# A change to a kernel

A Trainium2 kernel in raw Bass. Each change is traced through the code before it is run; then its result is given, and at the end why.

## The inputs

From the reference program:

~~~python
kernel_name = 'mk_seq_preln_d1_jaxref_r8_72a439'
_drawn_inputs = setup_inputs
def setup_inputs(seed: int=0):
    np.random.seed(seed)
    _w = jnp.asarray
    def _L0_attn_setup():
        import jax, jax.numpy as jnp
        import numpy as np
        B, N, D = (4, 512, 128)
        H, F = (16, 128)
        HD = D // H
        key = jax.random.key(seed)
        k1, k2, k3, k4, k5 = jax.random.split(key, 5)
        x = jax.random.normal(k1, (B, N, D), dtype=jnp.float32)
        W_qkv = jax.random.normal(k2, (3 * D, D), dtype=jnp.float32) * np.sqrt(2.0 / D)
        proj = jax.random.normal(k3, (H, HD, F), dtype=jnp.float32) / np.sqrt(HD)
        W_out = jax.random.normal(k4, (D, D), dtype=jnp.float32) * np.sqrt(2.0 / D)
        b_out = jnp.zeros((D,), dtype=jnp.float32)
        return {'x': x, 'W_qkv': W_qkv, 'proj': proj, 'W_out': W_out, 'b_out': b_out}
    _L0_attn_in = _L0_attn_setup()
    def _L0_ffn_setup():
        import jax, jax.numpy as jnp
        import numpy as np
        EMBED_DIM = 128
        HIDDEN_DIM = 512
        NUM_EXPERTS = 8
        TOP_K = 2
        key = jax.random.key(seed)
        ks = jax.random.split(key, 4)
        std1 = float(np.sqrt(2.0 / EMBED_DIM))
        std2 = float(np.sqrt(2.0 / HIDDEN_DIM))
        x = jax.random.normal(ks[0], (1, 256, EMBED_DIM), dtype=jnp.float32)
        w_router = jax.random.normal(ks[1], (EMBED_DIM, NUM_EXPERTS), dtype=jnp.float32) * 0.02
        w1 = jax.random.normal(ks[2], (NUM_EXPERTS, EMBED_DIM, HIDDEN_DIM), dtype=jnp.float32) * std1
        b1 = jnp.zeros((NUM_EXPERTS, HIDDEN_DIM), dtype=jnp.float32)
        w2 = jax.random.normal(ks[3], (NUM_EXPERTS, HIDDEN_DIM, EMBED_DIM), dtype=jnp.float32) * std2
        b2 = jnp.zeros((NUM_EXPERTS, EMBED_DIM), dtype=jnp.float32)
        return {'x': x, 'w_router': w_router, 'w1': w1, 'b1': b1, 'w2': w2, 'b2': b2}
    _L0_ffn_in = _L0_ffn_setup()
    _d = {'L0_attn_x': _L0_attn_in['x'], 'L0_attn_W_qkv': _L0_attn_in['W_qkv'], 'L0_attn_proj': _L0_attn_in['proj'], 'L0_attn_W_out': _L0_attn_in['W_out'], 'L0_attn_b_out': _L0_attn_in['b_out'], 'L0_ffn_w_router': _L0_ffn_in['w_router'], 'L0_ffn_w1': _L0_ffn_in['w1'], 'L0_ffn_b1': _L0_ffn_in['b1'], 'L0_ffn_w2': _L0_ffn_in['w2'], 'L0_ffn_b2': _L0_ffn_in['b2']}
    _x0 = _d['L0_attn_x']
    _d['L0_attn_x'] = jax.random.normal(jax.random.fold_in(jax.random.key(seed), 1), (8, 256, 128), dtype=_x0.dtype)
    del _x0
    return _d
def setup_inputs(seed=0):
    import zlib
    import numpy as np
    out = dict(_drawn_inputs(seed))
    spreads = {'L0_attn_b_out': (0.0, 0.1), 'L0_ffn_b1': (0.0, 0.377), 'L0_ffn_b2': (0.0, 0.378)}
    factors = {}
    for name, (base, spread) in spreads.items():
        noise = np.random.default_rng([zlib.crc32(name.encode()), seed]).standard_normal(out[name].shape)
        drawn = base * np.exp(spread * noise) if base else spread * noise
        out[name] = jnp.asarray(drawn.astype(out[name].dtype))
    for name, factor in factors.items():
        out[name] = (out[name] * factor).astype(out[name].dtype)
    return out
~~~

## The kernel

This version passes the check below. Parts that the changes do not touch are left out, as marked.

~~~python
import math
from contextlib import ExitStack
import concourse.bass as bass
from concourse import mybir
F32 = mybir.dt.float32
F32R = mybir.dt.float32r
BF16 = mybir.dt.bfloat16
U32 = mybir.dt.uint32
I32 = mybir.dt.int32
ALU = mybir.AluOpType
ACT = mybir.ActivationFunctionType
AX = mybir.AxisListType
P = 128
D = 128
B, N = 8, 256
T = B * N // P
TPB = N // P
# ... lines 18 to 24 left out
SLOT = 16
CH = 4
TC = T // CH
E, HID = 8, 512
C = HID // P
# ... lines 30 to 35 stand in the diff
BT = 256
CAP = T * P + BT
NB = 23
EARLY = 5
NSMALL = 4
NBIG = NB - NSMALL - EARLY
ER = 3
TRASH = E * CAP
XG_ROWS = TRASH + BT
# ... lines 45 to 53 left out
CV = dict(expert=(0, E), base=(E, 2 * E), thr=(2 * E, 3 * E), one=(3 * E, 4 * E), full=(4 * E, 5 * E),
          following=(5 * E, 6 * E), half=(6 * E, 7 * E), blk=(7 * E, 7 * E + NB), blkrow=(7 * E + NB, 7 * E + 2 * NB))
CV_COLS = 7 * E + 2 * NB
def build(nc, x, wqkvT, proj3, woT, bout, wr, wcat, b1, b2, ident, upper, cvec, dest, xg, y2, out):
    with ExitStack() as ctx:
        def sb(name, shape, dt=F32):
            return ctx.enter_context(nc.sbuf_tensor(name, shape, dt))
        def ps(name, shape):
            return ctx.enter_context(nc.psum_tensor(name, shape, F32))
        def sem(name):
            return ctx.enter_context(nc.semaphore(name))
# ... lines 65 to 70 left out
        w_raw = sb("w_raw", [P, 2, 2, HID])
        w1 = sb("w1", [P, E, 2, HID], F32R)
        w2 = sb("w2", [P, E, C, 2, D], F32R)
        b1_s = sb("b1_s", [P, E, C])
        b2_s = sb("b2_s", [E, D])
# ... lines 76 to 81 stand in the diff
        half_neg = sb("half_neg", [P, TC])
        warm = sb("warm", [P, 1])
        x_all = sb("x_all", [P, T, D])
        stats = sb("stats", [P, T, 6])
        mv = sb("mv", [P, T, 2])
# ... lines 87 to 90 left out
        v_z = sb("v_z", [P, 2, TPB, H, 2 * SLOT])
# ... lines 92 to 97 left out
        rden = sb("rden", [P, TPB * H])
        attn = sb("attn", [P, TPB, D])
        attnT = sb("attnT", [D, N])
        stats2 = sb("stats2", [P, 2, TPB, 6])
        mv2 = sb("mv2", [P, 2, TPB, 2])
        rstd2 = sb("rstd2", [P, 2, TPB])
        xn2 = sb("xn2", [P, 2, 2, RT, ROW])
# ... lines 105 to 109 left out
        top8 = sb("top8", [P, T, 8])
        etop = sb("etop", [P, T, 2])
        topi = sb("topi", [P, T, 8], U32)
        topf = sb("topf", [P, T, 2])
        chosen = sb("chosen", [P, T, 2, E])
# ... lines 115 to 121 stand in the diff
        nblk = sb("nblk", [P, E])
        nfloor = sb("nfloor", [P, E])
        early_n = sb("early_n", [P, E])
        odd = sb("odd", [P, E])
        odd_upto = sb("odd_upto", [P, E])
# ... lines 127 to 138 left out
        rowi = sb("rowi", [P, NB], I32)
# ... lines 140 to 147 left out
        w1_f = w1[:].bitcast(F32)
        spare = w_raw[:].rearrange("p a b n -> p (a b n)")
# ... lines 150 to 164 left out
        b1_e = of_spare((NB - EARLY) * C * E).rearrange("p (k c e) -> p k c e", c=C, e=E)
# ... lines 166 to 168 left out
        w2_v = w2[:].rearrange("p e c h d -> p e c (h d)")
# ... lines 170 to 181 left out
        x_b = x_all[:].rearrange("p (b j) d -> p b (j d)", j=TPB)
        def gel_of(ring, k, a):
            return ring[k % GS][:, a, :].rearrange("p (c n) -> p c n", c=2)[:, :, 0:halves(k) * P]
        def cvec_of(name):
            return cv[:, CV[name][0]:CV[name][1]]
# ... lines 187 to 190 left out
        x_ps = ps("x_ps", [P, 512])
# ... lines 192 to 194 left out
        rank_ps = x_ps[:, T * E:2 * T * E].rearrange("p (t e) -> p t e", e=E)
        count_ps = [x_ps[:, 2 * T * E + E * i:2 * T * E + E * (i + 1)] for i in range(2)]
# ... lines 197 to 200 left out
        w_in = [sem("w_in_even"), sem("w_in_odd")]
# ... lines 202 to 242 left out
        l2_mv = sem("l2_mv")
        l2_veps = sem("l2_veps")
        l2_rstd = sem("l2_rstd")
        l2_xn = sem("l2_xn")
        xn2T_ps = sem("xn2T_ps")
# ... lines 248 to 253 stand in the diff
        shifted = sem("shifted")
        topped = sem("topped")
        lexp_done = sem("lexp_done")
        mask_done = sem("mask_done")
        rank_mm = sem("rank_mm")
        rank_done = sem("rank_done")
        pos_done = sem("pos_done")
        gates_done = sem("gates_done")
        run_done = sem("run_done")
# ... lines 263 to 265 left out
        sent = [sem(f"sent_{r}") for r in range(NR)]
        count_mm = sem("count_mm")
        counted = sem("counted")
# ... lines 269 to 302 left out
        def tiles_of(r):
            return r * RT, (r + 1) * RT
        block = ctx.enter_context(nc.Block())
        @block.sync
        def _(sp):
            xt = x.rearrange("(b p j) d -> p b (j d)", p=P, j=TPB)
            sp.dma_start(x_b[:, 0:TC // TPB, :], xt[:, 0:TC // TPB, :]).then_inc(x_in[0], 16)
            sp.dma_start(ident_s[:], ident).then_inc(first_in, 16)
            sp.dma_start(wqkvT_s[:], wqkvT).then_inc(first_in, 16)
            sp.dma_start(x_b[:, TC // TPB:TC, :], xt[:, TC // TPB:TC, :]).then_inc(x_in[1], 16)
# ... lines 313 to 319 stand in the diff
                k = b % 2
                for g in range(G):
                    there = stack_first[g] if b == 0 else stack_in[k]
                    rows = slice(32 * g, 32 * g + 32)
# ... lines 324 to 334 left out
            sp.dma_start(xg[TRASH:TRASH + BT, :].rearrange("(p j) w -> p j w", j=2), fill[:]).then_inc(filled, 16)
            sp.wait_ge(hi_done, 1)
            sp.wait_ge(lo_done, 1)
            stack_batch(0)
            stack_batch(1)
            for b in range(2, B):
                sp.wait_ge(feat_mm, (b - 1) * U)
# ... lines 342 to 349 stand in the diff
            sp.wait_ge(vz_done, 2 * B)
            def w1_of(k):
                s = k % WS
                if k >= WS:
                    sp.wait_ge(hid_mm, C * (k - WS + 1))
# ... lines 355 to 385 stand in the diff
                    rows_of(k + 1)
            for s in range(YS):
                sp.wait_ge(y_sent[s], sent_upto(s, NB))
            yv = y2.rearrange("(p g c t) d -> p g (c t d)", p=P, g=NG, c=2)
            ov = out.rearrange("(b p j) d -> p b (j d)", p=P, j=TPB)
            for g in range(NG):
                sp.dma_start(y_in[:, g, :, :].rearrange("p c n -> p (c n)"), yv[:, g, :]).then_inc(y_back[g], 16)
            for g in range(NG):
                sp.wait_ge(res_done, g + 1)
                per = TG // TPB
# ... lines 396 to 398 left out
        def _(pool):
            pool.memset(half_neg[:], -0.5).then_inc(pool_set, 1)
# ... lines 401 to 406 left out
            for c in range(CH):
                ts = slice(c * TC, (c + 1) * TC)
                pool.wait_ge(ln_mv, TC * (c + 1))
                pool.tensor_scalar(rstd[:, ts], mv[:, ts, 1], EPS, None, ALU.add).then_inc(ln_veps, 1)
                pool.wait_ge(ln_veps, c + 1)
                pool.tensor_tensor(rstd[:, ts], rstd[:, ts], half_neg[:], ALU.pow).then_inc(ln_rstd, 1)
# ... lines 413 to 422 left out
            v_src = v_all[:].rearrange("p (b j) (s l h d) -> p b l (j s) h d", j=TPB, s=2, l=2, h=HG)
# ... lines 424 to 430 left out
            def rstd2_of(b):
                pool.wait_ge(l2_mv, 2 * b + 2)
                pool.tensor_scalar(rstd2[:, b % 2], mv2[:, b % 2, :, 1], EPS, None, ALU.add).then_inc(l2_veps, 1)
                pool.wait_ge(l2_veps, b + 1)
                pool.tensor_tensor(rstd2[:, b % 2], rstd2[:, b % 2], half_neg[:, 0:TPB], ALU.pow).then_inc(l2_rstd, 1)
            def dest_of(b):
                k, at = b // 2 % 2, TPB * (b % 2)
                if b >= 4:
                    pool.wait_ge(sent[b // 2 - 2], 32 * RT)
                for c in range(2):
                    pool.tensor_copy(xn2_u[:, k, c, at:at + TPB, D], dest_s[:, c, b * TPB:(b + 1) * TPB]).then_inc(dest_set, 1)
            def norm_of(b):
                rstd2_of(b)
                pool.wait_ge(l2_rstd, b + 1)
                k, at = b // 2 % 2, TPB * (b % 2)
                if b >= 4:
                    pool.wait_ge(xn2T_ps, b - 3)
                    pool.wait_ge(xn2_twice, b - 3)
                    pool.wait_ge(sent[b // 2 - 2], 32 * RT)
                for j in range(TPB):
                    t = b * TPB + j
                    pool.tensor_scalar(xn2[:, k, 0, at + j, 0:D], x_all[:, t, :], mv2[:, b % 2, j, 0:1], rstd2[:, b % 2, j:j + 1],
# ... lines 453 to 463 stand in the diff
                pool.wait_ge(pos_done, r + 1)
                pool.wait_ge(dest_set, 4 * (r + 1))
                if c:
                    pool.wait_ge(xn2_twice, 2 * (r + 1))
                else:
                    pool.wait_ge(l2_xn, t1)
                for t in range(t0 + lo, t0 + hi):
                    pool.indirect_dma_start(out=xg, out_offset=bass.IndirectOffsetOnAxis(posu[:, t, c:c + 1], 0),
                                            in_=xn2[:, r % 2, c, t - t0, :], in_offset=None, bounds_check=XG_ROWS - 1,
                                            oob_is_err=False).then_inc(sent[r], 16)
            v_z_of(0)
            for b in range(B):
# ... lines 476 to 478 left out
                    v_z_of(b + 1)
                if b == 0:
                    pool.wait_ge(consts_in, 16 * CONSTS)
                    pool.wait_ge(ln_xn, T)
# ... lines 483 to 506 stand in the diff
            for k in range(NB):
                s = k % YS
                pool.wait_ge(tag_done, k + 1)
                for j in range(halves(k)):
# ... lines 511 to 515 left out
        def _(dve):
# ... lines 517 to 522 left out
            def norm_of(c):
# ... lines 524 to 526 left out
                for j in range(TC):
                    t = c * TC + j
                    dve.tensor_scalar(xn[:, c % 2, j, :], x_all[:, t, :], mv[:, t, 0:1], rstd[:, t:t + 1],
                                      ALU.subtract, ALU.mult).then_inc(ln_xn, 1)
# ... lines 531 to 536 left out
            dve.memset(ones_b[:], 1.0).then_inc(ones_done, 1)
# ... lines 538 to 552 left out
            lo_of(1)
            dve.wait_ge(proj_split, 1)
            dve.tensor_tensor(proj_st[64:96, :], proj_raw[64:96, :], proj_st[64:96, :].bitcast(F32),
                              ALU.subtract).then_inc(proj_split, 1)
            lo_of(2)
# ... lines 558 to 563 stand in the diff
                for j in range(TPB):
                    dve.bn_stats(stats2[:, b % 2, j, :], x_all[:, b * TPB + j, :]).then_inc(l2_stats, 1)
            def l2_mv_of(b):
                dve.wait_ge(l2_stats, b * 2 + 2)
                for j in range(TPB):
                    dve.bn_aggr(mv2[:, b % 2, j, :], stats2[:, b % 2, j, :]).then_inc(l2_mv, 1)
            def den_of(b):
                dve.wait_ge(atok_ps, b + 1)
                dve.tensor_scalar(rden[:], by_head[:, :, HD], 1e-8, None, ALU.add).then_inc(den_done, 1)
            def rden_of(b):
                dve.wait_ge(den_done, b + 1)
                dve.reciprocal(rden[:], rden[:]).then_inc(rden_done, 1)
            def attn_of(b):
                dve.wait_ge(rden_done, b + 1)
                dve.tensor_tensor(attn[:].rearrange("p j (h d) -> p (j h) d", d=HD), by_head[:, :, 0:HD],
                                  rden[:].rearrange("p (t o) -> p t o", o=1).to_broadcast((P, TPB * H, HD)),
                                  ALU.mult).then_inc(attn_done, 1)
            def x1_of(b):
                dve.wait_ge(y_mm, b + 1)
                dve.tensor_tensor(x_b[:, b, :], mix_ps[:, 0:TPB * D], x_b[:, b, :], ALU.add).then_inc(x1_done, 1)
            steps = 0
            def link(ins):
                nonlocal steps
                steps += 1
                ins.then_inc(route, 1)
            def linked():
                dve.wait_ge(route, steps)
            def over_experts(a, n):
                return a.rearrange("p (t o) -> p t o", o=1).to_broadcast((P, n, E))
            def lmax_of(r):
                t0, t1 = tiles_of(r)
                dve.wait_ge(logit_mm, (r + 1) * RT // TPB)
                link(dve.tensor_reduce(lmax[:, t0:t1], logit_ps[:, t0:t1, :], AX.X, ALU.max))
            def shift_of(r):
                t0, t1 = tiles_of(r)
                linked()
                dve.tensor_tensor(ls[:, t0:t1, :], logit_ps[:, t0:t1, :], over_experts(lmax[:, t0:t1], RT),
                                  ALU.subtract).then_inc(shifted, 1)
            def top_of(r):
                t0, t1 = tiles_of(r)
# ... lines 604 to 607 left out
            def top_index_of(r):
                t0, t1 = tiles_of(r)
# ... lines 610 to 613 left out
            def topf_of(r):
                t0, t1 = tiles_of(r)
                linked()
                link(dve.tensor_copy(topf[:, t0:t1, :], topi[:, t0:t1, 0:2]))
            def chosen_of(r):
                t0, t1 = tiles_of(r)
                linked()
                en = cvec_of("expert").rearrange("p (o e) -> p o e", o=1).to_broadcast((P, 2 * RT, E))
                tf = topf[:, t0:t1, :].rearrange("p t (c o) -> p (t c) o", o=1).to_broadcast((P, 2 * RT, E))
                link(dve.tensor_tensor(chosen[:, t0:t1].rearrange("p t c e -> p (t c) e"), en, tf, ALU.is_equal))
            def mask_of(r):
                t0, t1 = tiles_of(r)
                linked()
                dve.tensor_tensor(mask[:, t0:t1, :], chosen[:, t0:t1, 0, :], chosen[:, t0:t1, 1, :],
                                  ALU.add).then_inc(mask_done, 1)
            def run_of(r):
                t0, t1 = tiles_of(r)
                dve.wait_ge(mask_done, r + 1)
                by_e = mask[:, t0:t1, :].rearrange("p t e -> p e t")
                link(dve.tensor_reduce(part[:], by_e, AX.X, ALU.add))
                linked()
                if r == 0:
                    dve.tensor_copy(run[:, 0, :], part[:]).then_inc(run_done, 1)
# ... lines 637 to 655 stand in the diff
                linked()
                dve.tensor_copy(posu[:, t0:t1, :], posf[:, t0:t1, :]).then_inc(pos_done, 1)
            def lsum_of(r):
                t0, t1 = tiles_of(r)
                dve.wait_ge(lexp_done, 2 * r + 2)
                link(dve.tensor_reduce(lsum[:, t0:t1], lexp[:, t0:t1, :], AX.X, ALU.add))
            def rsum_of(r):
                t0, t1 = tiles_of(r)
                linked()
                link(dve.reciprocal(lsum[:, t0:t1], lsum[:, t0:t1]))
            def gates_of(r):
                t0, t1 = tiles_of(r)
                linked()
                if r >= 2:
                    dve.wait_ge(sent[r - 2], 32 * RT)
# ... lines 671 to 677 stand in the diff
                dve.wait_ge(sent[b // 2 - 2], 32 * RT)
                for j in range(TPB):
                    t = b * TPB + j
                    dve.tensor_scalar(xn2[:, k, 0, at + j, 0:D], x_all[:, t, :], mv2[:, b % 2, j, 0:1], rstd2[:, b % 2, j:j + 1],
                                      ALU.subtract, ALU.mult).then_inc(l2_xn, 1)
            def stops(upto_e, n):
                return upto_e.rearrange("p (o e) -> p o e", o=1).to_broadcast((P, n, E))
            def numbers(n):
                return cvec_of("blk")[:, 0:n].rearrange("p (k o) -> p k o", o=1).to_broadcast((P, n, E))
            def compared(out, cnt, name, op):
                over_e = cnt.rearrange("p (e o) -> p e o", o=1).to_broadcast((P, E, E))
                steps_e = cvec_of(name).rearrange("p (o j) -> p o j", o=1).to_broadcast((P, E, E))
                return dve.tensor_tensor(out, over_e, steps_e, op)
            def early_blocks():
                n = EARLY
                dve.wait_ge(counted, 1)
                link(compared(over, early_n[:], "full", ALU.is_ge))
                linked()
                link(dve.tensor_reduce(nblk[:], over, AX.X, ALU.add))
                linked()
                link(dve.tensor_tensor_scan(upto[:], cvec_of("one"), nblk[:], 0.0, ALU.mult, ALU.add))
                linked()
                link(dve.tensor_tensor(past[:, 0:n, :], stops(upto[:], n), numbers(n), ALU.is_le))
                link(dve.scalar_tensor_tensor(out=from_row[:], in0=upto[:], scalar=-float(BT),
                                              in1=cvec_of("following"), op0=ALU.mult, op1=ALU.add))
                linked()
                link(dve.tensor_reduce(eblk[:, 0:n], past[:, 0:n, :], AX.X, ALU.add))
                link(dve.tensor_tensor(pastn[:, 0:n, :], past[:, 0:n, :], stops(from_row[:], n), ALU.mult))
                linked()
                dve.tensor_scalar(ei[:, 0:n], eblk[:, 0:n], float(E - 1), None, ALU.min).then_inc(list_done, 1)
                link(dve.tensor_reduce(first[:, 0:n], pastn[:, 0:n, :], AX.X, ALU.max))
                linked()
                link(dve.scalar_tensor_tensor(out=rowf[:, 0:n], in0=first[:, 0:n], scalar=0.0,
                                              in1=cvec_of("blkrow")[:, 0:n], op0=ALU.max, op1=ALU.add))
                linked()
                dve.tensor_scalar(rowi[:, 0:n], rowf[:, 0:n], float(TRASH), None, ALU.min).then_inc(list_done, 1)
                link(dve.tensor_scalar(taken_upto[:, 1:E + 1], upto[:], float(EARLY), None, ALU.min))
                linked()
                dve.wait_ge(taken_set, 1)
                dve.tensor_tensor(taken[:, 0:E], taken_upto[:, 1:E + 1], taken_upto[:, 0:E],
                                  ALU.subtract).then_inc(taken_set, 1)
            def last_blocks():
                n, m, at = NB - EARLY, NBIG, EARLY
                cnt = count_ps[1]
                dve.wait_ge(count_mm, 2)
                compared(over, cnt, "thr", ALU.is_gt).then_inc(counted, 1)
                compared(over_half, cnt, "half", ALU.is_gt).then_inc(counted, 1)
                dve.tensor_tensor(endi[:], cnt, cvec_of("base"), ALU.add).then_inc(ends_done, 1)
                dve.wait_ge(counted, 3)
                dve.wait_ge(taken_set, 2)
                link(dve.tensor_reduce(nblk[:], over, AX.X, ALU.add))
                link(dve.tensor_reduce(nfloor[:], over_half, AX.X, ALU.add))
                linked()
                link(dve.tensor_tensor(odd[:], nblk[:], nfloor[:], ALU.subtract))
                link(dve.tensor_tensor(nblk[:], nblk[:], taken[:, 0:E], ALU.subtract))
                linked()
                link(dve.tensor_tensor_scan(odd_upto[:], cvec_of("one"), odd[:], 0.0, ALU.mult, ALU.add))
                linked()
                link(dve.scalar_tensor_tensor(out=small[:], in0=odd_upto[:], scalar=float(NSMALL), in1=odd[:],
                                              op0=ALU.is_le, op1=ALU.mult))
                linked()
                link(dve.tensor_tensor(big[:, 0:E], nblk[:], small[:], ALU.subtract))
                link(dve.tensor_tensor_scan(small_upto[:], cvec_of("one"), small[:], 0.0, ALU.mult, ALU.add))
                linked()
                link(dve.tensor_tensor_scan(upto[:], cvec_of("one"), big[:, 0:E], 0.0, ALU.mult, ALU.add))
                link(dve.tensor_tensor(small_row[:], taken[:], big[:], ALU.add))
                link(dve.tensor_tensor(past[:, m:n, :], stops(small_upto[:], NSMALL), numbers(NSMALL), ALU.is_le))
                link(dve.tensor_scalar(first_row[:], taken[:, 0:1], float(BT), None, ALU.mult))
                linked()
                link(dve.tensor_tensor(past[:, 0:m, :], stops(upto[:], m), numbers(m), ALU.is_le))
                link(dve.tensor_tensor(from_row[:], taken[:, 1:E + 1], upto[:], ALU.subtract))
                link(dve.scalar_tensor_tensor(out=small_upto[:], in0=small_row[:, 1:E + 1], scalar=float(BT),
                                              in1=cvec_of("following"), op0=ALU.mult, op1=ALU.add))
                link(dve.tensor_scalar(small_row[:, 0:1], small_row[:, 0:1], float(BT), None, ALU.mult))
                linked()
                link(dve.scalar_tensor_tensor(out=from_row[:], in0=from_row[:], scalar=float(BT),
                                              in1=cvec_of("following"), op0=ALU.mult, op1=ALU.add))
                link(dve.tensor_tensor(pastn[:, m:n, :], past[:, m:n, :], stops(small_upto[:], NSMALL), ALU.mult))
                link(dve.tensor_reduce(eblk[:, 0:n], past[:, 0:n, :], AX.X, ALU.add))
                linked()
                link(dve.tensor_tensor(pastn[:, 0:m, :], past[:, 0:m, :], stops(from_row[:], m), ALU.mult))
                dve.tensor_scalar(ei[:, at:NB], eblk[:, 0:n], float(E - 1), None, ALU.min).then_inc(list_done, 1)
                linked()
                link(dve.tensor_reduce(first[:, 0:n], pastn[:, 0:n, :], AX.X, ALU.max))
                linked()
                link(dve.scalar_tensor_tensor(out=rowf[:, 0:m], in0=first[:, 0:m], scalar=first_row[:, 0:1],
                                              in1=cvec_of("blkrow")[:, 0:m], op0=ALU.max, op1=ALU.add))
                link(dve.tensor_scalar(rowf[:, m:n], first[:, m:n], small_row[:, 0:1], None, ALU.max))
                linked()
                dve.tensor_scalar(rowi[:, at:NB], rowf[:, 0:n], float(TRASH), None, ALU.min).then_inc(list_done, 1)
            def biases_of(full):
                n = EARLY if full else NB - EARLY
                at = 0 if full else EARLY
                dve.wait_ge(list_done, 2 if full else 4)
                mine = eblk[:, 0:n].rearrange("p (k o) -> p k o", o=1).to_broadcast((P, n, E))
                each = cvec_of("expert").rearrange("p (o e) -> p o e", o=1).to_broadcast((P, n, E))
                link(dve.tensor_tensor(is_e[:, 0:n, :], each, mine, ALU.is_equal))
                linked()
                for c in range(C):
                    b1_c = b1_s[:, :, c].rearrange("p (o e) -> p o e", o=1).to_broadcast((P, n, E))
                    link(dve.tensor_tensor(b1_e[:, 0:n, c, :], is_e[:, 0:n, :], b1_c, ALU.mult))
                linked()
# ... lines 780 to 786 stand in the diff
                    if b * U + u >= FR:
                        dve.wait_ge(feat_used, b * U + (u + 1 - FR))
                    dve.scalar_tensor_tensor(out=feats[:, u % FR, :], in0=exps[:, u % RING, :], scalar=1.0,
                                             in1=feat_ps[:, u % RING, :], op0=ALU.min, op1=ALU.max
                                             ).then_inc(feat_done, 1)
                    if b >= 2 and u == 0:
                        l2_stats_of(b - 2)
                    if b >= 2 and u == 1:
                        l2_mv_of(b - 2)
                    if b >= 1 and u == 6:
                        den_of(b - 1)
                    if b >= 1 and u == 7:
                        rden_of(b - 1)
                    if b >= 1 and u == 8:
                        attn_of(b - 1)
# ... lines 802 to 804 left out
                        behind[u]((b - 4) // 2)
                    if b >= 1 and u == 15:
                        if b == 1:
                            dve.wait_ge(xb_done, 1)
# ... lines 809 to 839 stand in the diff
            shift_of(r)
            top_of(r)
            top_index_of(r)
            topf_of(r)
            chosen_of(r)
# ... lines 845 to 851 stand in the diff
            lsum_of(r)
            rsum_of(r)
            gates_of(r)
            last_blocks()
# ... lines 856 to 879 left out
            def y_of(k):
# ... lines 881 to 884 left out
                for j in range(halves(k)):
                    dve.scalar_tensor_tensor(out=y_out[s][:, j, :], in0=y_ps[k % 2][:, j, D:2 * D],
                                             scalar=tag[:, k % MS, j, 1:2], in1=y_sum[s][:, j, :],
                                             op0=ALU.mult, op1=ALU.add).then_inc(yout_done, 1)
# ... lines 889 to 891 left out
            link(dve.tensor_tensor(gate, lexp[:], over_experts(lsum[:], T), ALU.mult))
            linked()
            dve.tensor_tensor(gate, gate, mask[:], ALU.mult).then_inc(gate_done, 1)
# ... lines 895 to 907 left out
            for g in range(NG):
                dve.wait_ge(bias_mm, g + 1)
                dve.tensor_tensor(x_g[:, g, :], feat_ps[:, g, :], x_g[:, g, :], ALU.add).then_inc(bias_done, 1)
            for g in range(NG):
                dve.wait_ge(bias_done, g + 1)
                dve.wait_ge(y_back[g], 16)
                dve.tensor_tensor(x_g[:, g, :], y_in[:, g, 0, :], x_g[:, g, :], ALU.add).then_inc(pair_done, 1)
                dve.wait_ge(pair_done, g + 1)
                dve.tensor_tensor(x_g[:, g, :], y_in[:, g, 1, :], x_g[:, g, :], ALU.add).then_inc(res_done, 1)
        @block.scalar
        def _(act):
            def xnT_of(c):
# ... lines 920 to 922 left out
                act.copy(xnT[:, c % 2, :], xnT_bank(c)[:]).then_inc(xnT_sb, 1)
            def hi_of(c):
                act.wait_ge(qk_mm, c + 1)
                act.copy(qk_hi[:, :, c * TC * P:(c + 1) * TC * P],
                         feat_ps[:, 2 * (c % 2):2 * (c % 2) + 2, :]).then_inc(hi_done, 1)
            def v_of(c):
                act.wait_ge(v_mm, c + 1)
                act.copy(v_all[:, c * TC:(c + 1) * TC, :],
# ... lines 931 to 933 left out
            act.copy(proj_st[0:KS - 1, :], proj_raw).then_inc(proj_split, 1)
# ... lines 935 to 943 left out
            def atT_of(b):
                act.wait_ge(feat_used, b * U + U)
                act.copy(atT[:], at_ps[:]).then_inc(atT_sb, 1)
            def attnT_of(b):
                act.wait_ge(attnT_ps, b + 1)
                act.copy(attnT[:], at_ps[:, 0:N]).then_inc(attnT_sb, 1)
            def xn2T_of(b):
# ... lines 951 to 953 left out
                act.copy(xn2T[:, b % 2, :], at_ps[:, N:2 * N]).then_inc(xn2T_sb, 1)
            def xn2_twice_of(b):
                k, at = b // 2 % 2, TPB * (b % 2)
                act.wait_ge(l2_xn, 2 * b + 2)
                if b >= 4:
                    act.wait_ge(sent[b // 2 - 2], 32 * RT)
                act.copy(xn2[:, k, 1, at:at + TPB, 0:D], xn2[:, k, 0, at:at + TPB, 0:D]).then_inc(xn2_twice, 1)
            def lexp_of(r):
                t0, t1 = tiles_of(r)
# ... lines 963 to 967 left out
            for b in range(B):
                k = b % 2
                for u in range(U):
# ... lines 971 to 974 left out
                        v_of(CH - 1)
                    if b >= 1 and u == 5:
                        atT_of(b - 1)
                    if b >= 2 and u == (8 if b % 2 else 10):
# ... lines 979 to 991 stand in the diff
                    if b >= 1 and u == 12:
                        attnT_of(b - 1)
                    if u == 13:
                        act.wait_ge(kvz_ps, b + 1)
                        src = kv_ps[:, 2 * F:4 * F].rearrange("p (s h l c) -> p l s h c", s=2, h=HG, l=2)
                        dst = kv_z[:].rearrange("p (s l h) c -> p l s h c", s=2, l=2)
                        for l in range(2):
                            cp = act.copy(dst[:, l, :, :, SLOT * l:SLOT * l + SLOT], src[:, l])
# ... lines 1000 to 1002 left out
            lexp_of(NR - 2)
# ... lines 1004 to 1009 left out
            lexp_of(NR - 1)
            act.activation(warm[:], half_neg[:, 0:1], ACT.Gelu_apprx_tanh)
            act.wait_ge(fill_set, 1)
            act.wait_ge(ends_done, 1)
            for e in range(E // 2):
                row = act.value_load(endi[0:1, e:e + 1], min_val=0, max_val=TRASH)
                act.dma_start(xg[bass.ds(row, BT), :].rearrange("(p j) w -> p j w", j=2), fill[:]).then_inc(filled, 16)
            def x_hi_of(k):
# ... lines 1018 to 1021 left out
                act.copy(x_hi[k % WS][:, 0:w], xT_ps[k % 2][:, 0:w]).then_inc(xhi_done, 1)
# ... lines 1023 to 1033 left out
            for k in range(NB):
                act.wait_ge(bias_set, 1 if k < EARLY else 2)
# ... lines 1036 to 1047 left out
                act.copy(gel_of(gel_hi, k, 1), gel_of(gel, k, 1)).then_inc(ghi_act, 1)
# ... lines 1049 to 1053 left out
            for g in range(NG):
                act.wait_ge(gateT_ps, g + 1)
                act.copy(gate_T[:, g, :], xT_ps[g % 2][0:E, :]).then_inc(gateT_sb, 1)
        @block.tensor
        def _(pe):
# ... lines 1059 to 1125 left out
            def atok_of(b):
                pe.wait_ge(atT_sb, b + 1)
                for j in range(TPB):
# ... lines 1129 to 1132 left out
            def attnT_of(b):
                pe.wait_ge(attn_done, b + 1)
                for j in range(TPB):
                    mm = pe.transpose(at_ps[:, j * P:(j + 1) * P], attn[:, j, :], ident_s[:])
                mm.then_inc(attnT_ps, 1)
            def y_of(b):
                pe.wait_ge(attnT_sb, b + 1)
                for j in range(TPB):
# ... lines 1141 to 1143 left out
            def xn2T_of(b):
                pe.wait_ge(l2_xn, b * 2 + 2)
                pe.wait_ge(atT_sb, b + 2 if b < B - 1 else B)
                for j in range(TPB):
                    mm = pe.transpose(at_ps[:, N + j * P:N + (j + 1) * P], xn2[:, b // 2 % 2, 0, TPB * (b % 2) + j, 0:D],
                                      ident_s[:])
                mm.then_inc(xn2T_ps, 1)
            def logits_of(b):
                pe.wait_ge(xn2T_sb, b + 1)
                for j in range(TPB):
                    mm = pe.matmul(logit_ps[:, b * TPB + j, :], xn2T[:, b % 2, j * P:(j + 1) * P], wr_s[:],
                                   start=True, stop=True)
                mm.then_inc(logit_mm, 1)
            def ranks_of(r):
# ... lines 1158 to 1163 stand in the diff
                    pe.matmul(rank_ps[:, t0:t1, :], ones_b[:], earlier, start=False, stop=False)
                for s in range(1, RT):
                    mm = pe.matmul(rank_ps[:, t0 + s:t1, :], ones_b[:], mask[:, t0:t1 - s, :], start=False,
                                   stop=(s == RT - 1))
                mm.then_inc(rank_mm, 1)
            for b in range(B):
# ... lines 1170 to 1172 left out
                for u in range(U):
# ... lines 1174 to 1180 left out
                    if b == 0 and u == 0:
                        v_of(CH - 1)
                    if b == 0 and u < 4:
                        keep_busy((2, 2, 1, 1)[u])
                    if b >= 1 and u in (2, 3, 4):
# ... lines 1186 to 1192 stand in the diff
                    if 4 <= u < 12:
                        kv_round(k, u - 4)
                    if b >= 1 and u == 7:
                        if b >= 2:
                            pe.wait_ge(x1_done, b - 1)
# ... lines 1198 to 1200 left out
                    if b >= 2 and u == (12 if b % 2 else 14):
                        if b in (4, 6):
                            pe.wait_ge(rank_done, (b - 4) // 2 + 1)
# ... lines 1204 to 1225 left out
            def counts_of(r, i):
                pe.wait_ge(run_done, r + 1)
                pe.matmul(count_ps[i], ones_b[:], run[:, r, :], start=True, stop=True).then_inc(count_mm, 1)
            pe.wait_ge(x1_done, B - 1)
            atok_of(B - 1)
            ranks_of(NR - 2)
            counts_of(NR - 2, 0)
# ... lines 1233 to 1235 left out
            pe.wait_ge(rank_done, NR - 1)
            pe.wait_ge(counted, 1)
# ... lines 1238 to 1241 left out
            ranks_of(NR - 1)
            counts_of(NR - 1, 1)
            pe.wait_ge(rank_done, NR)
            pe.wait_ge(counted, 3)
# ... lines 1246 to 1269 left out
            def down(k):
                pe.wait_ge(list_done, 2 if k < EARLY else 4)
                e = pe.value_load(ei[0:1, k:k + 1], min_val=0, max_val=E - 1)
# ... lines 1273 to 1310 left out
def kernel(L0_attn_x, L0_attn_W_qkv, L0_attn_proj, L0_attn_W_out, L0_attn_b_out, L0_ffn_w_router,
# ... lines 1312 to 1319 left out
    w1 = np.asarray(L0_ffn_w1)
    w2 = np.asarray(L0_ffn_w2).reshape(E, C, P, D).transpose(0, 2, 1, 3).reshape(E, P, C * D)
    cvec = np.zeros((P, CV_COLS), np.float32)
    for name, row in (("expert", np.arange(E)), ("base", CAP * np.arange(E)), ("thr", BT * np.arange(E)),
                      ("one", np.ones(E)), ("half", BT * np.arange(E) + P), ("full", BT * (np.arange(E) + 1)), ("following", CAP * (np.arange(E) + 1)), ("blk", np.arange(NB)), ("blkrow", BT * np.arange(NB))):
        cvec[:, CV[name][0]:CV[name][1]] = row
# ... lines 1326 to 1328 left out
    arrays = {
# ... lines 1330 to 1335 left out
        "wcat": np.stack([w1, w2], axis=2),
# ... lines 1337 to 1352 left out
~~~

## The check

Each version is built for the chip and then run in the instruction-level simulator with its race detector on. The run must end, and the outputs must be finite and agree with the reference within bounds. A version can fail by a data race, a semaphore race, a deadlock, NaN or inf, wrong values, a read of memory that it has not written, or a refusal by the build. The simulator fills memory that was never written with NaN and refuses most reads of bytes that still belong to an earlier tile. The race detector takes semaphore waits and drains, with what follows from them, as order. Queue order serves between TensorE's matmuls and transposes, except in the row-tile case below; on another engine it does not order a compute instruction's write after an earlier compute instruction's read, whatever the distance. It also counts as data races, when nothing orders them, two engines on one PSUM bank and 32-partition quadrant, reads included; two matmuls from different row tiles of one tiling mode into one bank and quadrant; and two Pool instructions in which different Q7 cores both read or both write the same 16 partitions, the cores being counted from each operand's start partition. A wait on an engine's compute instruction covers its earlier compute instructions. Most reads of SBUF or PSUM bytes last written under another tensor's name are refused, padding included.

## Change 1, to the kernel above

~~~diff
--- before.py
+++ after.py
@@ -30,6 +30,8 @@
 EPS = 1e-5
 WARM_UP = 3
 CONSTS = 5
+ORDER = (0, 1, 5, 2, 6, 3, 7, 4)
+HI_ON_ACT = 5
 RT = 4
 NR = T // RT
 ROW = 130
@@ -76,6 +78,7 @@
         upper_s = sb("upper_s", [P, P])
         upper_b = sb("upper_b", [P, P], BF16)
         ones_b = sb("ones_b", [P, P], BF16)
+        base_b = sb("base_b", [P, E], BF16)
         cv = sb("cv", [P, CV_COLS])
         dest_s = sb("dest_s", [P, 2, T], U32)
         fill = sb("fill", [P, 2, ROW])
@@ -115,7 +118,6 @@
         mask = sb("mask", [P, T, E], BF16)
         run = sb("run", [P, NR, E], BF16)
         part = sb("part", [P, E])
-        rank_s = sb("rank_s", [P, RT, E])
         prod = sb("prod", [P, RT, 2, E])
         posf = sb("posf", [P, T, 2])
         posu = sb("posu", [P, T, 2], U32)
@@ -248,6 +250,7 @@
         xn2T_sb = sem("xn2T_sb")
         logit_mm = sem("logit_mm")
         whi_done = sem("whi_done")
+        whi_pool = sem("whi_pool")
         wlo_done = sem("wlo_done")
         ones_done = sem("ones_done")
         route = sem("route")
@@ -313,7 +316,7 @@
             sp.dma_start(x_b[:, TC:B, :], xt[:, TC:B, :]).then_inc(x_in[2], 16)
             sp.dma_start(proj_raw, proj3).then_inc(projw_in, 16)
             for k in range(2):
-                sp.dma_start(w_raw[:, k, :, :], wcat[k]).then_inc(w_in[k], 16)
+                sp.dma_start(w_raw[:, k, :, :], wcat[ORDER[k]]).then_inc(w_in[k], 16)
             hi_v = qk_hi[:].bitcast(F32).rearrange("p s (b n) -> p s b n", n=N)
             lo_v = qk_lo[:].bitcast(F32).rearrange("p s (b n) -> p s b n", n=N)
             def stack_batch(b):
@@ -342,8 +345,10 @@
                 sp.wait_ge(hi_done, b // 2 + 1)
                 sp.wait_ge(lo_done, b // 2 + 1)
                 stack_batch(b)
-                sp.wait_ge(wlo_done, 2 * (b - 1))
-                sp.dma_start(w_raw[:, b % 2, :, :], wcat[b]).then_inc(w_in[b % 2], 16)
+                if b < HI_ON_ACT:
+                    for i in (2 * b - 2, 2 * b - 1):
+                        sp.wait_ge(wlo_done, 2 * (i - 1))
+                        sp.dma_start(w_raw[:, i % 2, :, :], wcat[ORDER[i]]).then_inc(w_in[i % 2], 16)
             sp.wait_ge(feat_mm, B * U)
             sp.wait_ge(list_done, 2)
             sp.wait_ge(wlo_done, 2 * E)
@@ -355,31 +360,36 @@
                     sp.wait_ge(gelu_done, C * (k - WS + 1))
                 e = sp.value_load(ei[0:1, k:k + 1], min_val=0, max_val=E - 1)
                 sp.dma_start(w1_slot_f[s], w1_f[:, bass.ds(e, 1), :, :]).then_inc(w1_in[s], 16)
-            def rows_of(k):
+            def row_of(k):
+                return sp.value_load(rowi[0:1, k:k + 1], min_val=0, max_val=TRASH)
+            def rows_of(k, row=None):
                 s = k % XS
+                if row is None:
+                    row = row_of(k)
                 if k >= XS:
                     sp.wait_ge(xT_mm, k - XS + 1)
                     sp.wait_ge(tag_done, k - XS + 1)
-                row = sp.value_load(rowi[0:1, k:k + 1], min_val=0, max_val=TRASH)
                 sp.dma_start(xgs[:, s, 0:halves(k), :],
                              xg[bass.ds(row, halves(k) * P), :].rearrange("(j p) w -> p j w", p=P)
                              ).then_inc(xg_in[s], 16)
             for k in range(WS):
                 w1_of(k)
+            early_rows = [row_of(k) for k in range(EARLY)]
             for r in range(ER):
                 sp.wait_ge(sent[r], 32 * RT)
             for k in range(EARLY):
-                rows_of(k)
+                rows_of(k, early_rows[k])
             sp.wait_ge(ends_done, 1)
             for e in range(E // 2, E):
                 row = sp.value_load(endi[0:1, e:e + 1], min_val=0, max_val=TRASH)
                 sp.dma_start(xg[bass.ds(row, BT), :].rearrange("(p j) w -> p j w", j=2), fill[:]).then_inc(filled, 16)
             w1_of(WS)
             sp.wait_ge(list_done, 4)
+            late_row = row_of(EARLY)
             for r in range(ER, NR):
                 sp.wait_ge(sent[r], 32 * RT)
             sp.wait_ge(filled, 16 * (E + 1))
-            rows_of(EARLY)
+            rows_of(EARLY, late_row)
             for k in range(WS + 1, NB):
                 w1_of(k)
                 if k + 1 < NB:
@@ -453,11 +463,21 @@
                                        ALU.subtract, ALU.mult).then_inc(l2_xn, 1)
                 dest_of(b)
             def w_lo_of(e):
-                pool.wait_ge(whi_done, 2 * e + 2)
-                pool.tensor_tensor(w1[:, e, 1, :], w_raw[:, e % 2, 0, :], w1_f[:, e, 0, :],
+                k = ORDER.index(e) % 2
+                if e < HI_ON_ACT:
+                    pool.wait_ge(whi_done, 2 * e + 2)
+                else:
+                    pool.wait_ge(whi_pool, 2 * (e - HI_ON_ACT) + 2)
+                pool.tensor_tensor(w1[:, e, 1, :], w_raw[:, k, 0, :], w1_f[:, e, 0, :],
                                    ALU.subtract).then_inc(wlo_done, 1)
-                pool.tensor_tensor(w2[:, e, :, 1, :], w_raw[:, e % 2, 1, :].rearrange("p (c d) -> p c d", d=D),
+                pool.tensor_tensor(w2[:, e, :, 1, :], w_raw[:, k, 1, :].rearrange("p (c d) -> p c d", d=D),
                                    w2[:, e, :, 0, :].bitcast(F32), ALU.subtract).then_inc(wlo_done, 1)
+            def w_hi_of(e):
+                i = ORDER.index(e)
+                pool.wait_ge(w_in[i % 2], 16 * (i // 2 + 1))
+                pool.tensor_copy(w1[:, e, 0, :], w_raw[:, i % 2, 0, :]).then_inc(whi_pool, 1)
+                pool.tensor_copy(w2[:, e, :, 0, :],
+                                 w_raw[:, i % 2, 1, :].rearrange("p (c d) -> p c d", d=D)).then_inc(whi_pool, 1)
             def send(r, c, lo=0, hi=RT):
                 t0, t1 = tiles_of(r)
                 pool.wait_ge(gates_done, r + 1)
@@ -483,24 +503,26 @@
                     pool.tensor_tensor(x_all[:], x_all[:],
                                        bout_s[:].rearrange("p (o d) -> p o d", o=1).to_broadcast((P, T, D)),
                                        ALU.add).then_inc(xb_done, 1)
-                if b <= 4:
+                if b < HI_ON_ACT:
                     w_lo_of(b)
+                if 1 <= b < HI_ON_ACT - 1:
+                    w_hi_of(b + 4)
+                    w_lo_of(b + 4)
                 if b == 5:
                     send(0, 0)
                     send(0, 1)
                 if b == 6:
-                    w_lo_of(5)
-                    w_lo_of(6)
                     send(1, 0)
                 if b == 7:
-                    w_lo_of(7)
                     send(1, 1)
-            rstd2_of(B - 2)
             dest_of(B - 2)
-            send(NR - 2, 0, 0, 2)
-            rstd2_of(B - 1)
             dest_of(B - 1)
-            send(NR - 2, 0, 2, RT)
+            send(NR - 2, 0)
+            pool.wait_ge(l2_mv, 2 * B)
+            pool.tensor_scalar(rstd2[:], mv2[:, :, :, 1], EPS, None, ALU.add).then_inc(l2_veps, 1)
+            pool.wait_ge(l2_veps, B - 1)
+            pool.tensor_tensor(rstd2[:].rearrange("p k j -> p (k j)"), rstd2[:].rearrange("p k j -> p (k j)"),
+                               half_neg[:, 0:2 * TPB], ALU.pow).then_inc(l2_rstd, 1)
             send(NR - 2, 1)
             send(NR - 1, 0)
             send(NR - 1, 1)
@@ -558,6 +580,7 @@
             lo_of(3)
             dve.wait_ge(route_in, 3 * 16)
             dve.tensor_copy(upper_b[:], upper_s[:]).then_inc(ones_done, 1)
+            dve.tensor_copy(base_b[:], cvec_of("base")).then_inc(ones_done, 1)
             by_head = mix_ps[:].rearrange("p (t c) -> p t c", c=SLOT)
             def l2_stats_of(b):
                 dve.wait_ge(x1_done, b + 1)
@@ -637,19 +660,14 @@
                 else:
                     dve.wait_ge(run_done, r)
                     dve.tensor_tensor(run[:, r, :], run[:, r - 1, :], part[:], ALU.add).then_inc(run_done, 1)
-            def rank_of(r):
+            def prod_of(r):
                 t0, t1 = tiles_of(r)
                 dve.wait_ge(rank_mm, r + 1)
-                base = cvec_of("base").rearrange("p (o e) -> p o e", o=1).to_broadcast((P, RT, E))
-                dve.tensor_tensor(rank_s[:], rank_ps[:, t0:t1, :], base, ALU.add).then_inc(rank_done, 1)
-            def prod_of(r):
+                rank = rank_ps[:, t0:t1, :].rearrange("p t (o e) -> p t o e", o=1).to_broadcast((P, RT, 2, E))
+                dve.tensor_tensor(prod[:], chosen[:, t0:t1], rank, ALU.mult).then_inc(rank_done, 1)
+            def pos_of(r):
                 t0, t1 = tiles_of(r)
                 dve.wait_ge(rank_done, r + 1)
-                rank = rank_s[:].rearrange("p t (o e) -> p t o e", o=1).to_broadcast((P, RT, 2, E))
-                link(dve.tensor_tensor(prod[:], chosen[:, t0:t1], rank, ALU.mult))
-            def pos_of(r):
-                t0, t1 = tiles_of(r)
-                linked()
                 link(dve.tensor_reduce(posf[:, t0:t1, :], prod[:], AX.X, ALU.add))
             def posu_of(r):
                 t0, t1 = tiles_of(r)
@@ -671,7 +689,7 @@
                 rs = lsum[:, t0:t1].rearrange("p (t o) -> p t o", o=1).to_broadcast((P, RT, 2))
                 dve.tensor_tensor(xn2[:, r % 2, :, :, D + 1].rearrange("p c t -> p t c"), etop[:, t0:t1, :], rs, ALU.mult).then_inc(gates_done, 1)
             def norm2_of(b):
-                dve.wait_ge(l2_rstd, b + 1)
+                dve.wait_ge(l2_rstd, B - 1)
                 k, at = b // 2 % 2, TPB * (b % 2)
                 dve.wait_ge(xn2T_ps, b - 3)
                 dve.wait_ge(xn2_twice, b - 3)
@@ -780,7 +798,7 @@
                 dve.tensor_reduce(b1_blk[:, at:at + n, :], b1_e[:, 0:n, :, :], AX.X, ALU.add).then_inc(bias_set, 1)
             before = {13: lmax_of, 14: shift_of, 15: top_of}
             behind = {0: top_index_of, 1: topf_of, 2: chosen_of, 3: mask_of, 4: run_of, 5: lsum_of, 6: rsum_of,
-                      9: rank_of, 10: prod_of, 11: pos_of, 12: posu_of, 13: gates_of}
+                      10: prod_of, 11: pos_of, 12: posu_of, 13: gates_of}
             for b in range(B):
                 for u in range(U):
                     dve.wait_ge(exp_done, b * U + (u + 1))
@@ -809,31 +827,30 @@
                         x1_of(b - 1)
             r = NR - 2
             top_index_of(r)
-            l2_stats_of(B - 2)
             topf_of(r)
-            l2_mv_of(B - 2)
+            lsum_of(r)
             chosen_of(r)
+            rsum_of(r)
             mask_of(r)
             run_of(r)
-            den_of(B - 1)
-            lsum_of(r)
-            rden_of(B - 1)
-            rsum_of(r)
-            attn_of(B - 1)
             gates_of(r)
-            dve.wait_ge(count_mm, 1)
-            dve.tensor_copy(early_n[:], count_ps[0]).then_inc(counted, 1)
-            rank_of(r)
             prod_of(r)
             pos_of(r)
             posu_of(r)
+            den_of(B - 1)
+            rden_of(B - 1)
+            attn_of(B - 1)
+            dve.wait_ge(count_mm, 1)
+            dve.tensor_copy(early_n[:], count_ps[0]).then_inc(counted, 1)
+            l2_stats_of(B - 2)
+            l2_mv_of(B - 2)
             x1_of(B - 1)
             l2_stats_of(B - 1)
             l2_mv_of(B - 1)
+            dve.wait_ge(wlo_done, 2 * E)
+            early_blocks()
             norm2_of(B - 2)
             norm2_of(B - 1)
-            dve.wait_ge(wlo_done, 2 * E)
-            early_blocks()
             biases_of(True)
             r = NR - 1
             lmax_of(r)
@@ -845,7 +862,6 @@
             mask_of(r)
             run_of(r)
             dve.wait_ge(count_mm, 2)
-            rank_of(r)
             prod_of(r)
             pos_of(r)
             posu_of(r)
@@ -979,13 +995,14 @@
                         xn2T_of(b - 2)
                     if b >= 2 and u == (9 if b % 2 else 14):
                         xn2_twice_of(b - 2)
-                    if u in (2, 3):
-                        act.wait_ge(w_in[k], (b // 2) * 16 + 16)
+                    if b < HI_ON_ACT and u in (2, 3):
+                        i = ORDER.index(b)
+                        act.wait_ge(w_in[i % 2], 16 * (i // 2 + 1))
                         if u == 2:
-                            act.copy(w1[:, b, 0, :], w_raw[:, k, 0, :]).then_inc(whi_done, 1)
+                            act.copy(w1[:, b, 0, :], w_raw[:, i % 2, 0, :]).then_inc(whi_done, 1)
                         else:
                             act.copy(w2[:, b, :, 0, :],
-                                     w_raw[:, k, 1, :].rearrange("p (c d) -> p c d", d=D)).then_inc(whi_done, 1)
+                                     w_raw[:, i % 2, 1, :].rearrange("p (c d) -> p c d", d=D)).then_inc(whi_done, 1)
                     if u == 11:
                         act.wait_ge(feat_used, b * U + 8)
                         act.copy(kvT[:], kv_ps[:, 0:2 * F]).then_inc(kvT_sb, 1)
@@ -1158,6 +1175,8 @@
                 t0, t1 = tiles_of(r)
                 pe.wait_ge(mask_done, r + 1)
                 pe.matmul(rank_ps[:, t0:t1, :], upper_b[:], mask[:, t0:t1, :], start=True, stop=False)
+                base = base_b[0:1, :].rearrange("p (o e) -> p o e", o=1).to_broadcast((1, RT, E))
+                pe.matmul(rank_ps[:, t0:t1, :], ones_b[0:1, :], base, start=False, stop=False)
                 if r:
                     pe.wait_ge(run_done, r)
                     earlier = run[:, r - 1, :].rearrange("p (o e) -> p o e", o=1).to_broadcast((P, RT, E))
@@ -1186,7 +1205,7 @@
                         attn_round(u - 1)
                     if b in (4, 6) and u == 8:
                         if b == 4:
-                            pe.wait_ge(ones_done, 2)
+                            pe.wait_ge(ones_done, 3)
                         ranks_of((b - 4) // 2)
                     if u == 4:
                         pe.wait_ge(vz_done, b * 2 + 2)
~~~

### Trace

1. The hunks, in order.
- `ORDER`, `HI_ON_ACT` are constants; `base_b` is a new bf16 [P, 8]; `rank_s` is dropped; `whi_pool` is a new semaphore.
- SP loads `wcat[ORDER[i]]` into `w_raw` slot i % 2, two per batch for b = 2..4.
- SP reads `rowi` into registers before its `sent` waits.
- Pool: `w_lo_of` uses the new slot, `w_hi_of` is new, and the tail does one merged `rstd2` step.
- DVE: `base_b` is written; `rank_of` is dropped, so `prod_of` reads `rank_ps` in PSUM; `norm2_of` waits `l2_rstd` at 7; the tail is reordered.
- ACT: high parts for experts 0..4 only.
- PE: a K = 1 matmul adds the base; `ones_done` is awaited at 3.

2. Weight loads. Do slots and counts agree? The index of each expert: 0→0, 1→1, 5→2, 2→3, 6→4, 3→5, 7→6, 4→7. Slot 0 takes 0, 5, 6, 7 and slot 1 takes 1, 2, 3, 4. Pool's low parts run `w_lo_of(b)`, then `w_lo_of(b + 4)` for b = 1..3, giving 0, 1, 5, 2, 6, 3, 7, 4, which is `ORDER`. SP's `sp.wait_ge(wlo_done, 2 * (i - 1))` before load i is therefore the end of load i - 2's readers: i = 2 waits 2 (expert 0), i = 4 waits 6 (expert 5), i = 7 waits 12 (expert 3). The ACT or Pool high copy is covered because `w_lo_of` waits on `whi_done` or `whi_pool` first. Expert 5 needs `whi_pool` 2, expert 7 needs 6; both match two increments per `w_hi_of`. `16 * (i // 2 + 1)` gives 32 for loads 2 and 3 and 64 for 6 and 7. Only one load per semaphore is in flight.

3. Can this interlock? SP at b = 2 issues the batch-2 stack, then load 2 (needs expert 0's low part) and load 3 (needs Pool's `w_lo_of(1)`, which needs ACT's batch 1, u = 3). Pool then waits for load 2 in `w_hi_of(5)`. At b = 4, load 7 needs ACT's batch 3, whose stack was issued at SP's b = 3. Each wait points to an earlier batch's stack, already issued, and `v_z_of(b + 1)` is printed before the weight work in Pool's batch. No cycle appears in the printed lines.

4. Merged `rstd2`. `rstd2_of` uses run through `norm_of` for batches 0..5, as the old tail took 6 and 7, though the calls are among lines left out. `l2_veps` is then 6, plus one is 7 = B - 1; `l2_rstd` likewise reaches 7, which `norm2_of` awaits. Shapes are [P, 2, 2] against `mv2[:, :, :, 1]`, and [P, 4] against `half_neg[:, 0:4]`. Does the write over `rstd2` follow the Pool reads in `norm_of(5)`? Queue order would not serve, but `send(NR - 2, 0)` waits `l2_xn` at t1 = 12, exactly the increments of batches 0..5. That wait orders it.

5. `base_b`. Values are multiples of 2304 = 9·256, at most 63·256, exact in bf16. Its writer is the third `ones_done` increment, and PE awaits 3. `cvec` comes before it through the `route_in` wait kept above. The K = 1 matmul starts at row 0, as the full matmul does, with `start=False` onto columns that the `start=True` matmul just set, so base is added on all 128 partitions. The row operands share partition 0, and a step of 0 in the moving operand is a free-dimension step. Nothing wrong is found there.

6. `prod_of` in the loop (r = 0, 1). It waits `rank_mm` r + 1 and reads `rank_ps[:, t0:t1, :]` directly, and it increments `rank_done`. PE waits `rank_done` `(b - 4) // 2 + 1` at the later unit of b = 4 and 6 before logits go into `x_ps`. The increment now sits on the only reader of `rank_ps`, so this stays sound. `pos_of` waits `rank_done`, so `prod` is complete before the reduce.

7. The DVE tail for r = NR - 2 = 2. Which wait stood before the PSUM read and which stands now? Before: `dve.wait_ge(count_mm, 1)`, the copy to `early_n`, then `rank_of(r)`. Now `prod_of(r)`, `pos_of(r)`, `posu_of(r)`, three attention steps, and only then `dve.wait_ge(count_mm, 1)`. On PE the tail is
`ranks_of(NR - 2)`
`counts_of(NR - 2, 0)`
back to back. `counts_of` waits only `run_done` at 3, which `run_of(2)` on DVE signalled before `gates_of` and `prod_of`; nothing makes it wait on `rank_done`. That wait, `pe.wait_ge(rank_done, NR - 1)`, comes after the count matmul.

8. Do the two touch one bank? `x_ps` is [P, 512] fp32, 2 KiB per partition, one bank. T·E = 128, so `rank_ps` is columns 128..255 and `count_ps[0]` is columns 256..263 of it. The ones matmul writes all 128 partitions, so all four quadrants. DVE reads columns 192..223 over all partitions. The columns are disjoint, but the Trainium skill's PSUM page says that a TensorE write and a VectorE read of one bank and quadrant collide even at disjoint columns, and the check counts it.

9. Could another DVE wait between cover it? `prod_of(2)` has `rank_mm` 3, set by the last matmul of `ranks_of`, which precedes the count matmul. `gates_of` waits `route` and `sent[0]`, and `lsum_of` waits `lexp_done`; for `sent[0]`, the work lies long before the count matmul. The unseen lines of `lexp_of` belong to ACT, which waits on logits. No printed chain starts at `count_mm`. In the other direction, PE does not wait for `prod_of`'s end either. The read and the write are unordered, and close in time: DVE is released by the rank matmul just as the count matmul issues. For r = 3 the line `dve.wait_ge(count_mm, 2)` is still in front of `prod_of(r)`, so only the r = 2 case is open.

10. Remaining places. SP's register reads: `row_of(0..4)` follow `sp.wait_ge(list_done, 2)`, and `row_of(EARLY)` follows `list_done` 4, so `rowi` is written. `early_blocks()` before `norm2_of` waits `counted` 1 and `wlo_done` 16, both met without `norm2_of`. The DVE tail's `den_of` waits `atok_ps` 8, which PE issues before `ranks_of`; `x1_of(B - 1)` waits `y_mm`, downstream of `attn_of`. No cycle is seen in these.

11. Weighing. Weights, counts, base and merged `rstd2` hold. The one fault is that moving `prod_of(NR - 2)` ahead of the `count_mm` wait leaves the VectorE read of `rank_ps` unordered with PE's write of `count_ps[0]` in the same bank. It does not depend on data, and it is met before any output could be compared. The forecast is a data race on the `x_ps` bank.

Verdict before the run: it fails with a data race (chance of passing: 5 in 100).

### Result

The version failed with a data race.

~~~text
PsumBankConflict: PSUM bank conflict (core 0): DVE READ(x_ps) and the earlier PE WRITE(x_ps) both use PSUM bank 7, partitions 0-31, and nothing orders them: the earlier instruction is PE instruction #743 and engine DVE is only synchronized with PE instructions through #742.
Prior Instruction I-4716 :  PE Matmult wait:S[run_done]>=3 out=[dt.float32@x_ps_set+256:[[512, 128], [1, 8]]] in=[dt.bfloat16@run_set+16:[[32, 128], [1, 8]], dt.bfloat16@ones_b_set:[[128, 128], [1, 128]]] start_tensor_calc=True stop_tensor_calc=True tile_size=(128, 128) tile_position=(0, 0)  update:S[count_mm]++1
Current Instruction I-2192 : DVE TensorTensor wait:S[rank_mm]>=3 out=[dt.float32@prod_set:[[64, 128], [1, 64]]] in=[dt.float32@chosen_set+128:[[256, 128], [1, 64]], dt.float32@x_ps_set+192:[[512, 128], [8, 4], [0, 2], [1, 8]]] op=AluOpType.mult  update:S[rank_done]++1
~~~

## Trying a fix

Steps 7 to 9 found this. The message's PE instruction #743, I-4716, is the `count_ps[0]` matmul at `x_ps` column 256; `prod_of(2)`, I-2192, reads from column 192 of the same bank 7. `rank_mm` 3 synchronizes DVE only through #742, while `count_mm` 1 is awaited too late.

~~~diff
--- before.py
+++ after.py
@@ -835,4 +835,5 @@
             run_of(r)
             gates_of(r)
+            dve.wait_ge(count_mm, 1)
             prod_of(r)
             pos_of(r)
@@ -841,5 +842,4 @@
             rden_of(B - 1)
             attn_of(B - 1)
-            dve.wait_ge(count_mm, 1)
             dve.tensor_copy(early_n[:], count_ps[0]).then_inc(counted, 1)
             l2_stats_of(B - 2)
~~~

`prod_of(2)` now starts after the count matmul, and the `early_n` copy stays behind the same wait. The matmul needs `run_done` 3, signalled by `run_of(2)` before the wait, and `atok_of(B - 1)` needs nothing that DVE issues after it, so no cycle appears. Later logits wait for `rank_done` 3 and `counted` 1. The risk left is a fault behind this one in the merged `rstd2` or the reordered tail, where left-out lines take part. Chance of passing: 84 in 100.

The patched version passed the check.

The pass confirms that the moved wait orders `prod_of(2)` after the count matmul and that no second fault stood behind it in the check; the patched version was not run on a chip. The patch cures the fault. It gives up `prod_of(2)` starting before the count matmul, and keeps the rest of the reordered tail. The `r = NR - 1` tail already has `dve.wait_ge(count_mm, 2)` in front of `prod_of(r)`.

## Why change 1 failed

The deciding rule is the check's, and the Trainium skill's PSUM page states it too: two engines on one bank and quadrant collide even at disjoint columns. In the kernel before the change, `dve.wait_ge(count_mm, 1)` and the `early_n` copy stood before `rank_of(r)`, then the PSUM reader.

By that page an overlap on a chip raises `PSUM_COLLISION` with mostly wrong reads; whether the two overlap in time there is not shown (not run).

The trace in hindsight. Steps 7 to 9 decide the verdict, and they hold on the missing order. Step 9's "close in time" is not shown by the printed code: the count matmul also waits for `run_done` 3, and `gates_of` stands between that increment and `prod_of` on DVE. The race needs only the missing order.

Some closings rest on left-out lines: the `norm_of` calls for batches 0 to 5 in step 4, the `cvec` order behind `route_in` in step 5, the logits after the `rank_done` wait in step 6, and `lexp_of` in step 9. The patched version keeps the weight order, merged `rstd2`, base matmul and early register reads, so the doubts of steps 4 to 6 are settled for the check together, though no run tested a hunk alone; for the chip that is not run. The doubt of step 9 is settled by the message of the failed run, which finds nothing that orders the two instructions.

To carry over. When a PSUM access is moved or merged on one engine, check which waits it leaves behind, and test it against every access of another engine to the same bank and quadrant, reads and disjoint columns included, not only the producer it waits for. Each such pair must be ordered one way or the other.
